# A change to a kernel

A Trainium2 kernel in Tile. Each change is traced through the code before it is run; then its result is given, and at the end why.

## The inputs

From the reference program:

~~~python
kernel_name = 'mk_macaron_d1_jaxref_r2_6da5e8'
~~~

The reference program's inputs, by name, type and shape:

~~~text
L0_attn_x: float32 [8, 1024, 512]
L0_attn_Wq: float32 [512, 512]
L0_attn_bq: float32 [512]
L0_attn_Wk: float32 [512, 512]
L0_attn_bk: float32 [512]
L0_attn_Wv: float32 [512, 512]
L0_attn_bv: float32 [512]
L0_attn_Wo: float32 [512, 512]
L0_attn_bo: float32 [512]
L0_ffn_w_router: float32 [512, 32]
L0_ffn_w_gate: float32 [32, 512, 512]
L0_ffn_w_up: float32 [32, 512, 512]
L0_ffn_w_down: float32 [32, 512, 512]
~~~

## The kernel

This version passes the check below. Parts that the changes do not touch are left out, as marked.

~~~python
import math
from contextlib import ExitStack
from types import SimpleNamespace
import numpy as np
import concourse.bass as bass
import concourse.tile as tile
from concourse import mybir
from concourse._compat import with_exitstack
from concourse.bass_types import dram_disjoint_views
from concourse.masks import make_identity, make_upper_triangular
F32 = mybir.dt.float32
I32 = mybir.dt.int32
BF16 = mybir.dt.bfloat16
AF = mybir.ActivationFunctionType
ALU = mybir.AluOpType
AX = mybir.AxisListType
PSUM = bass.MemoryType.PSUM
DRAM = bass.MemoryType.DRAM
P = 128
NHEAD = 16
HD = 32
EPS = 1e-5
CAPACITY_FACTOR = 1.25
G = 8
WAIT, PE, DVE = "wait", "pe", "dve"
def at_once(steps):
    while True:
        try:
            next(steps)
        except StopIteration as end:
            return end.value
def sorted_steps(widths):
    cuts = [r for r in range(len(widths)) if r == 0 or widths[r] != widths[r - 1]]
    return [(a, z, widths[a]) for a, z in zip(cuts, [*cuts[1:], len(widths)])]
class Block:
# ... lines 36 to 57 left out
    def constants(self, pool, w_router):
        nc = self.nc
        self.ident = pool.tile([P, P], F32, name="ident")
        make_identity(nc, self.ident)
        self.before = pool.tile([P, P], F32, name="before")
        make_upper_triangular(nc, self.before, val=1.0, diag=False)
        self.ones = pool.tile([P, P], F32, name="ones")
        nc.vector.memset(self.ones, 1.0)
        self.rev = pool.tile([P, G, self.E], F32, name="rev")
# ... lines 67 to 70 left out
        self.token = pool.tile([P, self.NT], F32, name="token")
# ... lines 72 to 75 left out
        self.w_router = pool.tile([P, self.KD, self.E], F32, name="w_router")
        nc.sync.dma_start(self.w_router, w_router.rearrange("(k p) e -> p k e", p=P))
        self.fold = pool.tile([P, self.E], F32, name="fold")
# ... lines 79 to 84 left out
        for n in (G // 2, G):
            self.going[n] = t = pool.tile([P, self.E, n + 1], F32, name=f"going{n}")
            nc.gpsimd.memset(t, 1.0)
            nc.gpsimd.memset(t[:, :, 0:1], 0.0)
        self.power = pool.tile([P, G], F32, name="power")
        nc.vector.memset(self.power, -0.5)
        NS, E, NB = self.NS, self.E, self.NB
        self.past, self.away, self.beyond = (
            pool.tile([P, self.NT], F32, name=name) for name in ("past", "away", "beyond")
        )
        for t, add in (
            (self.past, NS), (self.away, NS - E * P), (self.beyond, -self.T)
        ):
            nc.vector.tensor_scalar(t, self.token, float(add), None, ALU.add)
        R = NB * E
        self.own = pool.tile([R, E], F32, name="own")
        self.columns = pool.tile([R, R], F32, name="columns")
        self.number = pool.tile([E, 1], F32, name="number")
# ... lines 103 to 113 left out
        self.most = pool.tile([1, len(self.profiles) - 1, E], F32, name="most")
# ... lines 115 to 120 left out
        self.acts = [pool.tile([P, self.KF, self.C], F32, name=f"a{i}") for i in range(2)]
        for t in self.acts:
            nc.gpsimd.memset(t, 0.0)
    def stats(self, pool, mv, x):
        st = pool.tile([P, 6], F32, tag="bnst", bufs=4, name="st")
        self.nc.vector.bn_stats(st, x)
        self.nc.vector.bn_aggr(mv, st)
    def normalizing(self, pool, mv, to=None):
        nc, G = self.nc, mv.shape[1]
        r, n, r2, n2 = to or (
            pool.tile([P, G], F32, tag=name, name=name) for name in ("rstd", "nmr", "r2", "n2")
        )
        nc.vector.tensor_scalar(r, mv[:, :, 1], EPS, None, ALU.add)
        nc.gpsimd.tensor_tensor(r, r, self.power[:, 0:G], ALU.pow)
        yield WAIT, 2
        nc.vector.scalar_tensor_tensor(n, mv[:, :, 0], -1.0, r, ALU.mult, ALU.mult)
        nc.vector.tensor_scalar(r2, r, 0.5, 1.0, ALU.mult, ALU.add)
        nc.vector.tensor_scalar(n2, n, 0.5, None, ALU.mult)
        return r, n, r2, n2
    def normalize(self, h, x, by, j):
        r, n, _, _ = by
        self.nc.scalar.activation(
            h, x, AF.Identity, bias=n[:, j : j + 1], scale=r[:, j : j + 1]
        )
    def normalize_(self, h, x, by, j):
        r, n, _, _ = by
        self.nc.vector.tensor_scalar(
            h, x, r[:, j : j + 1], n[:, j : j + 1], ALU.mult, ALU.add
        )
    def rest(self, out, x, by, j, at=slice(0, P)):
        _, _, r2, n2 = by
        self.nc.vector.tensor_scalar(
            out, x, r2[at, j : j + 1], n2[at, j : j + 1], ALU.mult, ALU.add
        )
    def turned(self, psum, tag, x):
        tp = psum.tile([P, self.KD, P], F32, tag=tag, name="tp")
        for k in range(self.KD):
            self.nc.tensor.transpose(tp[:, k, :], x[:, k * P : (k + 1) * P], self.ident)
        return tp
    def transposed(self, psum, tag, out, x):
        self.copy(out, self.turned(psum, tag, x))
    def logits(self, hs, lg, pool, psum, tag, bufs=2, tags=None):
        xT = pool.tile([P, self.KD, 4 * P], F32, tag="xT", bufs=bufs, name="xT")
# ... lines 164 to 177 left out
    def routers(self, xT, lg, pool, psum, tag, bufs, apart=False):
# ... lines 179 to 181 left out
        pl = psum.tile([P, 4 * P], F32, tag=tag, name="pl")
# ... lines 183 to 189 left out
        parts = pool.tile(
# ... lines 191 to 195 left out
        lp = psum.tile([P, 4, E], F32, tag=tag, name="lp")
# ... lines 197 to 206 left out
    ):
        nc, E, C, G = self.nc, self.E, self.C, lg.shape[1]
        rev = self.rev[:, 0:G, :]
        def wide(name):
            return pool.tile([P, G, E], F32, tag=name, bufs=2 if apart else 1, name=name)
        deep = 4 if apart else 2
        def narrow(name, dtype=F32, bufs=2):
            return pool.tile([P, G], dtype, tag=name, bufs=bufs, name=name)
        def over_e(x):
            return x.unsqueeze(2).to_broadcast([P, G, E])
        token = self.token[:, t0 : t0 + G]
        ex = wide("ex")
        taken = pool.tile(
# ... lines 220 to 223 left out
        row = pool.tile([P, G, 2], F32, tag="row", bufs=deep, name="row")
# ... lines 225 to 235 left out
        run = pool.tile([P, E, G + 1], F32, tag=f"run{G}", bufs=2, name="run")
# ... lines 237 to 245 left out
        pp = psum.tile([P, E, G], F32, tag=tag, name="pp")
# ... lines 247 to 288 left out
    def front(self, pool, psum, x, rest, spare, carry, table, ranked):
# ... lines 290 to 293 left out
        mv = pool.tile([P, NT, 2], F32, name="mv", bufs=1)
        r, n = (pool.tile([P, NT], F32, name=name, bufs=1) for name in ("rstd", "nmr"))
        xs, lgs, xTs, work = {}, {}, {}, []
        state = SimpleNamespace(carry=carry, next=0)
        def load(t):
            xs[t // 4] = xq = pool.tile([P, 4, D], F32, tag="xq", bufs=7, name="xq")
            n = 4 if t else 1
            for j in range(0, 4, n):
                nc.sync.dma_start(
                    xq[:, j : j + n, :],
                    x[(t + j) * P : (t + j + n) * P, :].rearrange("(j p) d -> p j d", p=P),
                )
        def tile_of(t):
            return xs[t // 4][:, t % 4, :]
        def scaled(g):
            at = slice(starts[g], starts[g] + sizes[g])
            return self.normalizing(
                pool, mv[:, at, :], (r[:, at], n[:, at], rest[0][:, at], rest[1][:, at])
            )
        def routed(g):
            def counted(counts):
                state.carry = counts
                state.next += 1
                if state.next == len(sizes):
                    return ranked(counts)
            while state.next < g:
                yield WAIT, 1
            yield from self.route(
                starts[g], lgs[g], pool, psum, "lp", state.carry, table, spare, True, counted
            )
        def products(t):
            g = group[t]
            lg, at = lgs[g], t // 4 * 4 - starts[g]
            yield from self.routers(
                xTs.pop(t // 4), lg[:, at : at + 4, :], pool, psum, "lp", bufs=2, apart=True
            )
            if t + 1 == starts[g] + sizes[g]:
                work.append(routed(g))
        def advance():
            for steps in list(work):
                try:
                    while (next(steps) or (WAIT,))[0] != WAIT:
                        pass
                except StopIteration:
                    work.remove(steps)
# ... lines 339 to 341 left out
        for i in range(-ahead, NT + 2):
            if 0 <= (t := i + soon) < NT:
                hs[t] = pool.tile([P, D], F32, tag="h", bufs=soon + 2, name="h")
# ... lines 345 to 351 left out
            if 0 <= i < NT:
                g = group[i]
                if i == starts[g]:
                    lgs[g] = pool.tile([P, sizes[g], E], F32, tag="lg", bufs=3, name="lg")
                if i % 4 == 0:
                    xTs[i // 4] = pool.tile([P, KD, 4 * P], F32, tag="xT", bufs=3, name="xT")
# ... lines 358 to 371 left out
    def sorted(self, pool, psum, tag, counts):
        nc, E, R = self.nc, self.E, self.NB * self.E
        keys, mine = pool.tile([R, E], F32, name="keys"), pool.tile([R, E], F32, name="mine")
        key, rank = pool.tile([R, 1], F32, name="key"), pool.tile([R, 1], F32, name="rank")
        matrix = pool.tile([R, R], F32, name="matrix")
        order, arm = pool.tile([1, E], I32, name="order"), pool.tile([1, 1], I32, name="arm")
        pc = psum.tile([P, E], F32, tag=tag, name="pc")
# ... lines 379 to 387 left out
        def rest():
            pq = psum.tile([1, 2, E], F32, tag=tag, name="pq")
# ... lines 390 to 395 left out
            over = pool.tile([1, n, E], F32, name="over")
            some = pool.tile([1, n], F32, name="some")
            both = pool.tile([1, 1], F32, name="both")
# ... lines 399 to 405 left out
    def load(self, pool, order, r, weights, hold=None):
# ... lines 407 to 412 left out
        for name, w in zip(("wg", "wu", "wd"), weights):
            t = pool.tile([P, w.shape[1] // P, w.shape[2]], F32, tag=name, name=name)
# ... lines 415 to 419 left out
    def experts(self, table, ranks, src, dst, weights, loaded=None, others=None):
        nc, tc, E = self.nc, self.tc, self.E
        views = dram_disjoint_views(dst, E * self.NB + (self.NT if others else 0))
        F = mybir.EngineType
        matrix, order, arm = ranks
        which = nc.values_load(
            arm[0:1, 0:1], min_val=0, max_val=len(self.profiles) - 1,
            skip_runtime_bounds_check_because="a sum of so many comparisons",
        )
        for i in tc.Switch(which, len(self.profiles)):
            widths = self.profiles[i]
            with (
                tc.tile_pool(name="ew", bufs=2) as wp,
                tc.tile_pool(name="ea", bufs=2) as ap,
                tc.tile_pool(name="eps", bufs=2, space=PSUM) as ps,
                tc.manual_schedule(engines={F.PE, F.Activation, F.DVE, F.Pool}),
            ):
                expert = Expert(self, (wp, ap, ps), src, views, others)
                places = expert.places(table, matrix)
                next(places)
                now = expert.gather(0, widths[0])
                next(places, None)
                now.weights = loaded or self.load(wp, order, 0, weights, hold="wu")
                expert.begin(now)
# ... lines 444 to 456 left out
class Expert:
    def __init__(self, s, pools, src, views, others=None):
        self.s, self.nc, self.others = s, s.nc, others
        self.wp, self.ap, self.ps = pools
        self.src, self.views = src, views
    def places(self, table, matrix):
        nc, s, ap, n = self.nc, self.s, self.ap, self.s.last
        E, R = s.E, s.NB * s.E
        self.come, self.go = (
            ap.tile([P, R], I32, tag=name, bufs=1, name=name) for name in ("come", "go")
        )
        ids, self.gates = (
            ap.tile([P, R], F32, tag=name, bufs=1, name=name) for name in ("ids", "gates")
        )
        self.matrix = matrix
        self.rows = rows = ap.tile([R, P, 2], F32, tag="slots", bufs=1, name="slots")
        nc.sync.dma_start(rows, table[0 : s.NS, :].rearrange("(r s) c -> r s c", s=P))
        nc.vector.tensor_copy(rows[R - E : R, n:P, :], rows[R - E : R, 0:n, :])
        for i, at in enumerate((ids, self.gates)):
            pt = self.ps.tile([P, R], F32, tag="tp", name="pt")
            nc.tensor.matmul(pt, rows[:, :, i], matrix, start=True, stop=True)
            if i == 0:
                nc.vector.tensor_scalar(self.come, pt, float(s.T - 1), None, ALU.min)
# ... lines 480 to 487 left out
    def parts(self, width):
        s = self.s
        return 1 if width <= (s.NB - 1) * P else 4 if width <= s.quarter else 2
    def quarters(self, widths):
        nc, s, ap = self.nc, self.s, self.ap
        E, R, n = s.E, s.NB * s.E, P // 4
        few = [r for r, width in enumerate(widths) if self.parts(width) == 4]
        if not few:
            return
        assert few == list(range(few[0], few[-1] + 1)) and few[0] > 4
        last = slice(R - E, R)
        at = slice(R - E + few[0], R - E + few[-1] + 1)
        rows = ap.tile([R, 4, n * 2], F32, tag="four", bufs=1, name="four")
# ... lines 501 to 507 left out
        for i in range(2):
            pt = self.ps.tile([P, len(few)], F32, tag="tp", name="pt")
            nc.tensor.matmul(
                pt, rows[last, :, i], self.matrix[last, at], start=True, stop=True
            )
# ... lines 513 to 521 left out
    def begin(self, to):
        nc, s, ap = self.nc, self.s, self.ap
        to.mv = ap.tile([P, to.NB, 2], F32, tag="mv", name="mv")
        to.by = [
            ap.tile([P, to.NB], F32, tag=name, name=name) for name in ("rstd", "nmr", "r2", "n2")
        ]
        to.b = ap.tile([P, s.NB, s.D], F32, tag="b", name="b")
        to.bT = ap.tile([P, s.KD, s.C], F32, tag="bT", name="bT")
        steps = []
        for i in range(to.NB):
            at = slice(i, i + 1)
            s.stats(ap, to.mv[:, i, :], to.x[:, i, :])
            steps.append(s.normalizing(ap, to.mv[:, at, :], [t[:, at] for t in to.by]))
            next(steps[i])
            if i:
# ... lines 537 to 539 left out
        tps = [
            self.ps.tile([P, s.NB * P], F32, tag=tag, name="tp") for tag in ("tp", "up", "tp", "up")
        ]
        C = min(to.NB * P, s.C)
        for i in range(to.NB):
            s.normalize(to.b[:, i, :], to.x[:, i, :], to.by, i)
            for k, tp in enumerate(tps):
                nc.tensor.transpose(
                    tp[:, i * P : (i + 1) * P], to.b[:, i, k * P : (k + 1) * P], s.ident
                )
        for k, tp in enumerate(tps):
            (nc.scalar.copy if k % 2 else nc.vector.tensor_copy)(to.bT[:, k, 0:C], tp[:, 0:C])
        self.rests(to)
    def gather(self, r, width):
        nc, s = self.nc, self.s
        NB = -(-width // P)
        x = self.ap.tile([P, s.NB, s.D], F32, tag="x", bufs=3, name="x")
        for i in range(NB):
            nc.gpsimd.indirect_dma_start(
                out=x[:, i, :], out_offset=None, in_=self.src,
                in_offset=bass.IndirectOffsetOnAxis(
                    ap=self.come[:, i * s.E + r : i * s.E + r + 1], axis=0
                ),
            )
        return SimpleNamespace(r=r, width=width, NB=NB, x=x)
    def fetch_others(self, r):
        s = self.s
        n = s.NT // s.E
        x = self.ap.tile([P, n, s.D], F32, tag="all", name="all")
        self.nc.sync.dma_start(
            x, self.src[r * n * P : (r + 1) * n * P, :].rearrange("(j p) d -> p j d", p=P)
        )
        return x
    def put_others(self, r, x):
        s, (scale, shift, spare) = self.s, self.others
        n = s.NT // s.E
        for j in range(n):
# ... lines 577 to 586 left out
    def measure(self, to):
        to.mv = self.ap.tile([P, to.NB, 2], F32, tag="mv", name="mv")
        for i in range(to.NB):
            self.s.stats(self.ap, to.mv[:, i, :], to.x[:, i, :])
        to.steps = self.s.normalizing(self.ap, to.mv)
        next(to.steps)
    def scales(self, to):
        to.by = at_once(to.steps)
    def normalize(self, to):
        to.b = self.ap.tile([P, self.s.NB, self.s.D], F32, tag="b", name="b")
        for i in range(to.NB):
            self.s.normalize(to.b[:, i, :], to.x[:, i, :], to.by, i)
    def rests(self, to):
# ... lines 600 to 602 left out
        if parts > 1:
            n, d = P // parts, s.D // parts
            to.rest = self.ap.tile([P, s.D // 2], F32, tag="rest", name="rest")
# ... lines 606 to 611 left out
    def transpose(self, to, ks):
        nc, s = self.nc, self.s
        C = min(to.NB * P, s.C)
        if 0 in ks:
            to.bT = self.ap.tile([P, s.KD, s.C], F32, tag="bT", name="bT")
        for k in ks:
            tp = self.ps.tile([P, to.NB * P], F32, tag="tp", name="tp")
            for i in range(to.NB):
                nc.tensor.transpose(
                    tp[:, i * P : (i + 1) * P], to.b[:, i, k * P : (k + 1) * P], s.ident
                )
            nc.vector.tensor_copy(to.bT[:, k, 0:C], tp[:, 0:C])
    def gated(self, to, f):
        nc, s, width = self.nc, self.s, to.width
        gp, up = (
            self.ps.tile([P, width], F32, tag=name, name=name) for name in ("gp", "up")
        )
        for acc, w in zip((gp, up), to.weights):
            for k in range(s.KD):
                nc.tensor.matmul(
                    acc, w[:, k, f * P : (f + 1) * P], to.bT[:, k, 0:width],
                    start=(k == 0), stop=(k == s.KD - 1),
                )
        sg = self.ap.tile([P, s.C], F32, tag="sg", name="sg")
        nc.scalar.activation(sg[:, 0:width], gp, AF.Silu)
        return sg[:, 0:width], up
    def feed(self, now, following, after):
# ... lines 639 to 641 left out
        a, wd = s.acts[now.r % 2], now.weights[2]
        others = self.fetch_others(now.r) if self.others else None
        if following:
            self.measure(following)
        later = after and after()
        for f in range(KF):
            sg, up = self.gated(now, f)
            if following and f == 0:
                self.scales(following)
                self.normalize(following)
            nc.vector.tensor_tensor(a[:, f, 0 : now.width], sg, up, ALU.mult)
            if following and f == 1:
                self.rests(following)
        if others:
            self.put_others(now.r, others)
        for i in range(now.NB):
            if following and i < 2:
                self.transpose(following, range(i * s.KD // 2, (i + 1) * s.KD // 2))
            yp = self.ps.tile([P, s.D], F32, tag="yp", name="yp")
            ys = self.ap.tile([P, s.D], F32, tag="ys", bufs=3, name="ys")
# ... lines 662 to 664 left out
            if i < s.NB - 1:
                for f in range(KF):
                    nc.tensor.matmul(
                        yp, a[:, f, i * P : (i + 1) * P], wd[:, f, :],
                        start=(f == 0), stop=(f == KF - 1),
                    )
                nc.vector.scalar_tensor_tensor(ys, yp, gate, now.x[:, i, :], ALU.mult, ALU.add)
            else:
                for f in range(KF):
                    for c in range(parts):
                        nc.tensor.matmul(
                            yp[c * n : (c + 1) * n, 0:part], a[:, f, i * P : i * P + n],
                            wd[:, f, c * part : (c + 1) * part],
# ... lines 678 to 689 left out
class Sides:
    def __init__(self, take):
        self.take = take
    def tile(self, shape, dtype, tag=None, name=None):
        assert dtype == F32
        n = int(np.prod(shape[1:]))
        bank = self.take()[0 : shape[0], 0:n]
        if len(shape) == 2:
            return bank
        return bank.rearrange("p (a b) -> p a b", a=shape[1])
class Attention:
    SLOTS = 16
    def __init__(
        self, s, L, B, x1, x2, out, table, inverse, zero, ranking, weights, biases, cos, sin
    ):
# ... lines 705 to 708 left out
        self.inverse, self.ranking = inverse, ranking
        self.done = set()
        self.there = set()
        self.routed = 0
        self.weights, self.biases, self.cos, self.sin = weights, biases, cos, sin
# ... lines 714 to 720 left out
    def start(self, task, rank=2):
        entry = [task, None, 0, rank]
        self.queue(entry)
        self.advance(entry)
    def queue(self, entry):
        self.tasks.insert(sum(other[3] <= entry[3] for other in self.tasks), entry)
    def product(self):
        if entry := self.ready(PE):
            self.tasks.remove(entry)
            self.queue(entry)
            self.advance(entry)
    def advance(self, entry):
        try:
            kind, n = next(entry[0])
        except StopIteration:
            self.tasks.remove(entry)
            return
        entry[1:3] = (kind, self.now + n) if kind == WAIT else (kind, n)
    def ready(self, kind):
        for entry in self.tasks:
            if entry[1] == kind and (kind != WAIT or entry[2] <= self.now):
                return entry
        return None
    def step(self, share, most=2.4):
        self.credit = min(self.credit + share, max(share, most))
        for entry in list(self.tasks):
            while entry in self.tasks:
                if entry[1] == WAIT and entry[2] <= self.now:
                    self.advance(entry)
                elif entry[1] == DVE and self.credit >= entry[2]:
                    self.credit -= entry[2]
                    self.advance(entry)
                else:
                    break
    def finish(self):
        while self.tasks:
            self.now += 1
            self.step(100)
            while self.ready(PE):
                self.product()
    def pair(self, place):
        return self.places[place]
    def apart(self):
        seen = {t.tensor.name: [] for t in self.places}
        for inst in self.nc.cur_bb.bb.instructions:
            used = {}
            for o in (*getattr(inst, "outs", ()), *getattr(inst, "ins", ())):
                name = getattr(getattr(o, "tensor", None), "name", None)
                if name in seen:
                    bank = 1024 if o.dtype == BF16 else 512
                    at = o.offset % (2 * bank)
                    to = at + sum(step * (n - 1) for step, n in list(o.ap)[1:])
                    used.setdefault(name, set()).update(range(at // bank, to // bank + 1))
            for name, banks in used.items():
                past = seen[name]
                if len(banks) == 1:
                    for other, there in past:
                        if other.engine != inst.engine and len(there) == 1 and there != banks:
                            self.tc.declare_no_dep(inst, other, reason="two banks of one pair")
                past.append((inst, banks))
                whole = [n for n, (_, there) in enumerate(past) if len(there) == 2]
                if len(whole) > 1:
                    del past[: whole[-2]]
    def take(self):
        if self.spare is not None:
            return self.spare.pop(0)
        if not self.loose:
            t = self.pair(self.round % 4)
            self.round += 1
            self.loose = [t[:, 0, :], t[:, 1, :]]
        return self.loose.pop(0)
    def group(self, lo, hi, bank, tiled):
        self.piece = (lo, hi, bank, tiled)
        try:
            next(self.half)
        except StopIteration:
            self.half = None
    def whole(self, f):
        self.piece = (0, 512, self.take(), False)
        at_once(f())
    def chain(self, terms):
        lo, hi, acc, tiled = self.piece
        w = HD if tiled else P
        for i, (one, two) in enumerate(terms):
            for a in range(0, P, w):
                self.nc.tensor.matmul(
                    acc[a : a + w, lo:hi], one[:, a : a + w], two[:, lo:hi],
                    start=(i == 0), stop=(i == len(terms) - 1),
                )
        return lo, hi, acc
    def stage(self, top, sum_, fill, begin, whole=False):
        self.loose = []
        for i in range(self.SLOTS):
# ... lines 814 to 817 left out
            b, d, a, c = self.roles
            side = self.pair(b if top and sum_ else d if top else c)
            weigh = i % 2 == 0 and self.behind
            first, second = (side[:, (i + n) % 2, :] for n in range(2))
            self.spare = [first]
# ... lines 823 to 825 left out
            if sum_:
                self.behind.append((*sum_, i, self.prs))
            if self.half:
                assert i not in fill
                self.group(P, 512, second, False)
            elif i in fill:
                self.half = fill[i]()
                if whole:
                    self.group(0, 512, second, False)
                else:
                    self.group(0, P, second, bool(weigh))
            if not (top and sum_ or self.half or i in fill):
                self.spare.append(second)
            for _ in list(self.spare):
                self.product()
            self.step(2.0)
            self.roles = [d, a, b, c]
        self.spare = None
    def last_sums(self):
        if self.behind:
            self.weighed(self.take())
    def run(self):
        nc, tc = self.nc, self.tc
        F, KD = mybir.EngineType, self.KD
        with (
            tc.tile_pool(name="bw", bufs=1) as wp,
            tc.tile_pool(name="b", bufs=2) as pool,
            tc.tile_pool(name="bps", bufs=1, space=PSUM) as pairs,
        ):
            self.pool, self.pairs, self.psum = pool, pairs, Sides(self.take)
            self.places = [pairs.tile([P, 2, 512], F32, name=f"s{n}") for n in range(4)]
            self.constants(wp)
            with tc.manual_schedule(engines={F.PE, F.Activation, F.DVE, F.Pool}):
                self.s.copy = nc.vector.tensor_copy
                later = self.opening()
                units = [(b, c) for b in range(self.B) for c in range(KD)]
                for i, (b, c) in enumerate(units):
                    self.stage(
                        (b, c), units[i - 1] if i else None, self.fill(b, c, later),
                        self.begin(b, c), whole=(i == 0),
                    )
                b = self.B - 1
                self.stage(
                    None, units[-1], dict(zip((9, 10, 11, 12), self.output(b, 0))),
                    {13: [(2, self.finished(b, 0))]}, whole=True,
                )
                self.last_sums()
                for f in self.output(b, 1):
                    self.whole(f)
                    self.now += 1
                    self.step(100)
                    self.product()
                self.start(self.finished(b, 1, self.ranked))
# ... lines 879 to 881 left out
    def begin(self, b, c):
        tasks = {}
        if c == 0 and b + 1 < self.B:
            tasks[1] = [(1, self.prepare(b + 1, 0, 3))]
        if c == 1 and b > 0:
            tasks[2] = [(0, self.loaded(3))]
        if c == 2:
# ... lines 889 to 898 left out
    def fill(self, b, c, ahead):
# ... lines 900 to 904 left out
        if c == 0:
            v, self.v_groups = self.v_groups[:4], self.v_groups[4:]
            return dict(zip((0, 2, 4, 6, 8, 10, 12, 14), qk + v))
        first, others = [], []
        if c == 1:
            first = self.v_groups
# ... lines 911 to 913 left out
        if c == 3:
            if b + 1 < self.B:
                self.v_groups = self.values(b + 1)
                others, self.v_groups = self.v_groups[:3], self.v_groups[3:]
        else:
            others, self.o_groups = self.o_groups[:3], self.o_groups[3:]
        return (
            dict(zip((0,), first)) | dict(zip((2, 4, 8, 12), qk)) | dict(zip((6, 10, 14), others))
        )
    def following(self, b, c):
        return (b, c + 1) if c + 1 < self.KD else (b + 1, 0)
    def constants(self, wp):
        nc, s, KD, L = self.nc, self.s, self.KD, self.L
        bq, bk, bv, _ = self.biases
        self.cs, self.sn = (a.rearrange("p k c -> p (k c)")[:, 0:L] for a in s.acts)
        self.bias = wp.tile([P, 3, KD], F32, name="bias")
        for i, a in enumerate((bq, bk, bv)):
            nc.sync.dma_start(self.bias[:, i, :], a)
        self.scale = 1.0 / math.sqrt(HD)
# ... lines 933 to 935 left out
        self.turn = self.pool.tile([P, P], F32, tag="xT", bufs=1, name="turn")
# ... lines 937 to 940 left out
        self.ident16 = wp.tile([P, P], BF16, name="ident16")
        nc.vector.tensor_copy(self.ident16, s.ident)
        self.ones16 = wp.tile([P, P], BF16, name="ones16")
        nc.vector.memset(self.ones16, 1.0)
        self.pieces = [wp.tile([P, 4, 4, HD], BF16, name=f"pieces{i}") for i in range(2)]
        for t in self.pieces:
            nc.vector.memset(t, 0.0)
        self.bo16 = wp.tile([P, s.D], BF16, name="bo16")
        nc.gpsimd.memset(self.bo16, 0.0)
    def load(self, which):
        self.w_vo = self.pool.tile([P, self.KD, self.s.D], F32, tag="wvo", bufs=1, name="wvo")
        self.nc.sync.dma_start(
            self.w_vo, self.weights[which].rearrange("(k p) e -> p k e", p=P)
        )
    def loaded(self, which):
        self.load(which)
        if which == 3 and not self.biased:
            self.biased = True
            yield from self.output_bias()
    def output_bias(self):
        nc, pool, KD, D = self.nc, self.pool, self.KD, self.s.D
        bo = pool.tile([P, D], F32, tag="xr", name="bo")[0:1, :]
# ... lines 963 to 965 left out
        pb = self.psum.tile([P, D], F32, tag="m", name="pb")[0:1, :]
        for k in range(KD):
            nc.tensor.matmul(
                pb, self.bias[:, 2, k : k + 1], self.w_vo[:, k, :],
                start=(k == 0), stop=(k == KD - 1),
            )
        nc.vector.tensor_tensor(bo, bo, pb, ALU.add)
        piece = pool.tile([P, D], BF16, tag="rs", name="piece")[0:1, :]
# ... lines 974 to 978 left out
    def prepare(self, b, half, later):
        nc, s, pool, D = self.nc, self.s, self.pool, self.s.D
        while half and (b, 0) not in self.there:
            yield WAIT, 1
        xs = []
        for j in range(4):
            t = b * self.LT + half * 4 + j
            x = pool.tile([P, D], F32, tag="xt", bufs=4, name="xt")
            nc.sync.dma_start(x, self.x1[t * P : (t + 1) * P, :])
            xs.append(x)
        yield WAIT, 1
        since = self.now
        mv = pool.tile([P, 4, 2], F32, tag="mv", name="mv")
        for j, x in enumerate(xs):
            yield DVE, 0.9
            s.stats(pool, mv[:, j, :], x)
# ... lines 995 to 997 left out
        self.hT[b, half] = hT = pool.tile([P, self.KD, 4 * P], F32, tag="hT", bufs=3, name="hT")
        for j, x in enumerate(xs):
            yield DVE, 0.5
            s.normalize_(x, x, by, j)
            yield PE, 0.6
            s.transposed(self.psum, "m", hT[:, :, j * P : (j + 1) * P], x)
        self.there.add((b, half))
    def opening(self):
        nc, s, pool, psum = self.nc, self.s, self.pool, self.psum
        def fetch(half):
            xs = []
            for j in range(4):
                t = half * 4 + j
                tag, bufs = (("xt", 4), ("oT", 10))[half]
                x = pool.tile([P, s.D], F32, tag=tag, bufs=bufs, name="xt")
                nc.sync.dma_start(x, self.x1[t * P : (t + 1) * P, :])
                xs.append(x)
            return xs
        xs = [fetch(0)]
# ... lines 1017 to 1019 left out
        nc.sync.dma_start(self.sn, self.sin)
        xs.append(fetch(1))
        bys, steps = [], []
        for half in range(2):
            mv = pool.tile([P, 4, 2], F32, tag="mv", name="mv")
            by = [
                pool.tile([P, 4], F32, tag=name, name=name) for name in ("rstd", "nmr", "r2", "n2")
            ]
            bys.append((mv, by))
            self.hT[0, half] = pool.tile(
                [P, self.KD, 4 * P], F32, tag="hT", bufs=3, name="hT"
            )
        def measure(half, j):
            mv, by = bys[half]
            at = slice(j, j + 1)
            s.stats(pool, mv[:, j, :], xs[half][j])
            steps.append(s.normalizing(pool, mv[:, at, :], [t[:, at] for t in by]))
            next(steps[-1])
            if len(steps) > 1:
                at_once(steps[-2])
        def normalize(half, j):
            x = xs[half][j]
            s.normalize(x, x, bys[half][1], j)
        def turn(half, j):
            tp = s.turned(psum, None, xs[half][j])
            copy = nc.vector.tensor_copy if j % 2 else nc.scalar.copy
            copy(self.hT[0, half][:, :, j * P : (j + 1) * P], tp)
# ... lines 1047 to 1051 left out
        for j in range(4):
            if j == 3:
                normalize(0, j)
            turn(0, j)
        self.there.add((0, 0))
        q0, k0, k1, q1 = self.project(0, 0, True)
        for j in range(4):
            measure(1, j)
        at_once(steps[-1])
        self.whole(k0)
        for j in range(4):
            normalize(1, j)
        self.whole(q0)
        self.now += 1
        self.step(100)
        for j in range(4):
            turn(1, j)
        self.there.add((0, 1))
        self.whole(k1)
        self.load(2)
        self.finish()
        return [q1]
    def load_qk(self, which, b, c):
        if b == self.B:
            return
        self.w_qk[which, b, c] = w = self.pool.tile(
            [P, self.KD, P], F32, tag=f"w{which}", bufs=2 - which, name="wqk"
        )
        self.nc.sync.dma_start(
            w, self.weights[which][:, c * P : (c + 1) * P].rearrange("(k p) e -> p k e", p=P)
        )
    def project(self, b, c, first=False):
# ... lines 1084 to 1089 left out
        for which, n in ((0, 0), (1, 0), (1, 1), (0, 1)):
            def group(n=n, which=which):
                assert (b, n) in self.there, (b, c, n)
                if n == 0:
                    name = "qk"[which]
                    dst[which] = pool.tile([P, self.L], F32, tag=name, bufs=3, name=name)
                raw = pool.tile([P, 512], F32, tag="raw", name="raw")
                early, w = first and (n == 0 or which == 1), self.w_qk[which, b, c]
                while True:
                    lo, hi, acc = self.chain(
# ... lines 1100 to 1116 left out
                self.start(at(dst[which], b, c, which, n, raw), rank=0)
            work.append(group)
        return work
    def turned(self, dst, b, c, which, n, raw):
        nc, pool = self.nc, self.pool
        cols = slice(n * 512, (n + 1) * 512)
        yield WAIT, 1
        rot = self.psum.tile([P, 512], F32, tag=f"s{which}", name="rot")
        nc.tensor.matmul(rot, self.turn, raw, start=True, stop=True)
        away = pool.tile([P, 512], F32, tag="rot", name="rot")
        nc.vector.tensor_tensor(away, rot, self.sn[:, cols], ALU.mult)
        nc.gpsimd.tensor_tensor(raw, raw, self.cs[:, cols], ALU.mult)
        nc.vector.tensor_tensor(dst[:, cols], raw, away, ALU.add)
        yield from self.moved(dst, b, c, which, n)
    def moved(self, dst, b, c, which, n):
        nc, pool = self.nc, self.pool
        cols = slice(n * 512, (n + 1) * 512)
        if which == 0:
            while self.now < self.until.get(n, 0):
                yield WAIT, 1
            self.swapped[b, c, n] = t = pool.tile([P, 512], F32, tag="swapped", name="swapped")
            places = [(h, h ^ 1) for h in range(P // HD)]
        else:
            if n == 0:
                self.cross[b, c] = pool.tile([P, 512], F32, tag="cross", name="cross")
            t = self.cross[b, c]
            places = [(h ^ n, h ^ 1 ^ n) for h in (0, 2)]
        for to, of in places:
# ... lines 1145 to 1148 left out
    def rotated(self, dst, b, c, which, n, raw):
        nc, pool = self.nc, self.pool
        cols = slice(n * 512, (n + 1) * 512)
        rot = pool.tile([P, 512], F32, tag="rot", name="rot")
# ... lines 1153 to 1164 left out
    def values(self, b):
# ... lines 1166 to 1168 left out
        for t in range(LT):
            def group(t=t):
                v = self.pool.tile([P, D], F32, tag="v", bufs=12, name="v")
                hT, at = self.hT[b, t // 4], t % 4 * P
                while True:
                    lo, hi, acc = self.chain(
                        [(hT[:, k, at : at + P], self.w_vo[:, k, :]) for k in range(KD)]
                    )
                    nc.vector.tensor_copy(v[:, lo:hi], acc[:, lo:hi])
                    if hi == D:
                        break
                    yield
                self.v[b][t] = v
            work.append(group)
        return work
    def scores(self, i, top, sum_):
# ... lines 1185 to 1188 left out
        if sum_:
# ... lines 1190 to 1200 left out
            for pair, sb in sbs:
# ... lines 1202 to 1207 left out
                self.prs[pair] = pr = pool.tile([P, 2, 512], F32, tag="pr", bufs=6, name="pr")
# ... lines 1209 to 1213 left out
        if top:
# ... lines 1215 to 1218 left out
            if i % 8 == 0:
                self.held = {
                    name: pool.tile([P, 4, n], F32, tag=name, name=name)
# ... lines 1222 to 1249 left out
    def rows_of(self, b, c, g, nm, se):
# ... lines 1251 to 1253 left out
        over = pool.tile([P, 4, 4], F32, tag="sum", name="sum")
        for pair, total in se.items():
# ... lines 1256 to 1263 left out
        bank = self.psum.tile([P, 512], F32, name="tp16")
# ... lines 1265 to 1272 left out
        self.mrow[b, c, g] = row = pool.tile([P, 512], BF16, tag="mrow", name="mrow")
        nc.vector.tensor_copy(row, tp.rearrange("p t q -> p (t q)"))
        few = pool.tile([16, P], F32, tag="few", bufs=1, name="few")
# ... lines 1276 to 1279 left out
        self.over[b, c, g] = d = pool.tile([P, 512], F32, tag="d", name="d")
# ... lines 1281 to 1284 left out
    def weighed(self, po):
        nc, LT, behind = self.nc, self.LT, self.behind
        self.behind = []
        b, c, i, _ = behind[0]
        n, t = divmod(i, LT)
        for j, (_, _, _, prs) in enumerate(behind):
# ... lines 1291 to 1296 left out
        if t == 0:
            self.oT[b, c, n] = oT = self.pool.tile([P, 512], F32, tag="oT", bufs=10, name="oT")
# ... lines 1299 to 1304 left out
    def output(self, b, half):
# ... lines 1306 to 1309 left out
        for j in range(4):
            def group(j=j):
                if j == 0:
                    self.mv[b, half] = pool.tile([P, 4, 2], F32, tag="mv3", name="mv3")
                t = b * self.LT + half * 4 + j
                tag, bufs = ("xt", 4) if last and not half else ("oT", 10) if last else ("xr", 2)
                x = pool.tile([P, D], F32, tag=tag, bufs=bufs, name="xr")
# ... lines 1317 to 1332 left out
    def measured(self, mv, x):
        yield DVE, 0.9
        self.s.stats(self.pool, mv, x)
    def ranked(self, counts):
        self.ranks, steps = self.s.sorted(self.ranking, self.psum, "m", counts)
        return steps
    def finished(self, b, half, counted=None):
# ... lines 1340 to 1346 left out
        def fetch(j):
            x = pool.tile([P, D], F32, tag="h3", name="h3")
            nc.sync.dma_start(x, self.x2[(first + j) * P : (first + j + 1) * P, :])
            return x
        def put(j, x, apply):
            rest = pool.tile([P, D], F32, tag="rs", name="rs")
            apply(rest, x)
            nc.sync.dma_start(self.out[(first + j) * P : (first + j + 1) * P, :], rest)
        def rows():
            xs = [fetch(0)]
            yield WAIT, 2
            for j in range(4):
                if j < 3:
                    xs.append(fetch(j + 1))
                yield DVE, 1.0
                put(j, xs[j], lambda rest, x: s.rest(rest, x, by, j))
                s.normalize_(xs[j], xs[j], by, j)
                yield xs[j]
        def put_kept(j):
            _, _, r2, n2 = by
            put(
                j, self.kept[half][j], lambda rest, x: nc.scalar.activation(
                    rest, x, AF.Identity, bias=n2[:, j : j + 1], scale=r2[:, j : j + 1]
                )
            )
        def last_rows():
# ... lines 1373 to 1375 left out
            for j, x in enumerate(self.kept[half]):
                tag, bufs = ("xt", 4) if half else ("h3", 2)
                h = pool.tile([P, D], F32, tag=tag, bufs=bufs, name="h3")
# ... lines 1379 to 1385 left out
        lg = pool.tile([P, 4, s.E], F32, tag="lg", name="lg")
# ... lines 1387 to 1405 left out
):
    nc = tc.nc
    B, L, D = x.shape
    E, _, F = w_gate.shape
    T = B * L
    s = Block(nc, tc, T, D, E, F)
    NT, NG = s.NT, s.NT // G
    dram = ctx.enter_context(tc.tile_pool(name="dram", bufs=1, space=DRAM))
    x1 = nc.dram_tensor("first_rows", [T, D], F32, kind="Internal").ap()
    x2 = dram.tile([T, D], F32, name="x2")
    tables = [dram.tile([s.NS + T, 2], F32, name=f"table{i}") for i in range(2)]
    inverse = [dram.tile([P // HD, 512], F32, name=f"inverse{i}") for i in range(2)]
    const = ctx.enter_context(tc.tile_pool(name="const", bufs=1))
    s.constants(const, w_router)
    zero = const.tile([P, E], F32, name="zero")
    nc.vector.memset(zero, 0.0)
    rest = [const.tile([P, NT], F32, name=f"rest{i}") for i in range(2)]
    spare = const.tile([P, NT], I32, name="spare")
    weights = (w_gate, w_up, w_down)
    ranking = ctx.enter_context(tc.tile_pool(name="ranking", bufs=1))
    xf = x.rearrange("b l d -> (b l) d")
    of = out.rearrange("b l d -> (b l) d")
    F_ = mybir.EngineType
    first = ExitStack()
    et = first.enter_context(tc.tile_pool(name="et", bufs=1))
    with (
        tc.tile_pool(name="a", bufs=2) as pool,
        tc.tile_pool(name="aps", bufs=4, space=PSUM) as psum,
        tc.manual_schedule(engines={F_.PE, F_.Activation, F_.DVE, F_.Pool}),
    ):
        none = pool.tile([P, s.NS // P, 2], F32, tag="none", bufs=1, name="none")
# ... lines 1437 to 1443 left out
        def ranked(counts):
            found, steps = s.sorted(ranking, psum, "lp", counts)
            ranks.extend(found)
            return steps
# ... lines 1448 to 1457 left out
def rope(L):
    f = np.float32
    inv = f(1.0) / np.power(f(10000.0), np.arange(0, HD, 2, dtype=f) / f(HD))
    freqs = inv[:, None] * np.arange(L, dtype=f)[None, :]
    c, s = np.cos(freqs).astype(f), np.sin(freqs).astype(f)
    return np.tile(np.concatenate([c, c]), (P // HD, 1)), np.tile(
        np.concatenate([-s, s]), (P // HD, 1)
    )
def kernel(**inputs):
# ... lines 1467 to 1479 left out
    for name, a in given.items():
        a = np.ascontiguousarray(a)
        arrays[f"in_{name}"] = a
        args[name] = nc.dram_tensor(
            f"in_{name}", a.shape, mybir.dt.from_np(a.dtype), kind="ExternalInput"
        ).ap()
    out = nc.dram_tensor("out", x.shape, F32, kind="ExternalOutput").ap()
# ... lines 1487 to 1491 left out
~~~

## The check

Each version is built for the chip and then run in the instruction-level simulator with its race detector on. The run must end, and the outputs must be finite and agree with the reference within bounds. A version can fail by a data race, a semaphore race, a deadlock, NaN or inf, wrong values, a read of memory that it has not written, or a refusal by the build. The simulator fills memory that was never written with NaN and refuses most reads of bytes that still belong to an earlier tile. Tile gives a tile its slot at its first write; tiles of one tag take their slots in the order in which the code first writes them, while other ready work may be reordered; a deadlock over slots is found when the kernel is built.

## Change 1, to the kernel above

~~~diff
--- before.py
+++ after.py
@@ -765,7 +765,8 @@
         for inst in self.nc.cur_bb.bb.instructions:
             used = {}
             for o in (*getattr(inst, "outs", ()), *getattr(inst, "ins", ())):
-                name = getattr(getattr(o, "tensor", None), "name", None)
+                o = getattr(o, "bass_ap", None)
+                name = o.tensor.name if o is not None else None
                 if name in seen:
                     bank = 1024 if o.dtype == BF16 else 512
                     at = o.offset % (2 * bank)
~~~

### Trace

1. The diff has one hunk, in `Attention.apart`. For each operand of each instruction, the name used to come from `o.tensor.name`. Now `o` is rebound to `o.bass_ap`, or None, and the name comes from `o.tensor.name`. The later lines `o.dtype`, `o.offset` and `list(o.ap)[1:]` therefore read the rebound object. The buffers concerned are the four PSUM pairs `s0` to `s3`, each `[P, 2, 512]` F32. No tile, tag, shape, semaphore or engine instruction changes.

2. Can the new lines raise an exception? An operand without `bass_ap` gives `o = None`, so `name = None`. `seen` is keyed by `t.tensor.name` strings, so `None in seen` is false and the body that would use `o.dtype` is skipped. An operand with a `bass_ap` needs a `.tensor.name`. An access pattern holds a tensor handle with a name, an offset and a `[step, count]` list, which are the fields read here. That closes without an error, provided `bass_ap` is such a pattern. The printed lines do not show its class.

3. Two cases follow. In case (a), operands have no `bass_ap`. `used` stays empty, no `declare_no_dep` is issued, and every dependency stays. Any extra ordering between two banks of a pair costs time. Such edges run from later to earlier instructions in traced order, so they make no cycle with edges that also follow that order. In case (b), operands carry `bass_ap`. The declarations are then made from its fields, perhaps for the first time, so their truth has to be tested.

4. Bank arithmetic for F32: a row has 1024 elements and `bank = 512`. `t[:, 0, :]` has offset 0, so `at = 0`, `to = 511` and the banks are {0}. `t[:, 1, :]` has offset 512, `to = 1023`, giving {1}. The whole pair `[[1024,128],[512,2],[1,512]]` gives `to = 512 + 511 = 1023`, so {0, 1}.

5. Can a start partition other than 0 spoil this? `chain` writes `acc[a : a + w, lo:hi]` with `a = 32, 64, 96` when tiled. The offset is `a * 1024 + bank start + lo`, and modulo 1024 the partition part vanishes. For `a = 96`, bank 1, columns 0:128, `at = 512`, `to = 639`, giving {1}. For the second piece, 128:512, `at = 640`, `to = 1023`, again {1}. The skipped first dimension is the partition dimension, consistent with the Trainium skill's statement that an operand's partitions come from dim 0 alone.

6. Rearranged banks: `Sides.tile` slices `[0:shape[0], 0:n]` and may split `p (a b)`. For `tp` with `[P, 4, 128]`, steps 128 and 1 give `3*128 + 127 = 511`, within one bank. A `[P, E]` tile is a prefix of one bank. For a BF16 view the row is 2048 elements and `bank = 1024`, so a view of bank 1 at offset 1024 gives {1}. The building of the `tp16` view is left out. If it had another tensor name it would not be in `seen`, and its dependencies would stay.

7. Does the loop release a pair that shares a bank? It requires `len(banks) == 1`, `len(there) == 1` and `there != banks`, with different engines. An instruction using both banks through several operands merges them with `update`, gets length 2 and is never released. Matmul into bank 0 by PE beside an ACT read of bank 1 is released. The Trainium skill states that a collision needs the same bank and quadrant, and that different banks run clean. The physical accesses are disjoint.

8. Can pruning lose a needed edge? `del past[: whole[-2]]` only forgets candidates for release. With whole accesses at indices 5 and 9, entries 0 to 4 go; that can leave more dependencies, never fewer.

9. Can a released edge have carried another edge transitively? Sequence: PE writes bank 0 (A), DVE touches bank 1 (B), ACT reads bank 0 (C). Dropping C–B is safe if C–A is recorded itself, and unsafe if the tracker kept only the last accessor of the whole tensor. Deps are described as bank-level, with any same-bank pair of two engines within a tensor serialized, so A–C stands as its own edge. The time at which `apart` is called is left out, and the builder's reduction of edges is not printed. This stays a residual risk.

10. Reuse of slots: the four pairs are allocated once with `bufs=1` and held for the pool, so no release moves. SBUF results keep their own tracked dependencies, since the declaration names only pairs of instructions. Could one released pair also share an SBUF tile, such as PE reading `hT` that ACT writes while the banks differ? If PE transposes into bank 0 and ACT copies bank 1 into an SBUF operand of that very matmul, the declaration would name a real SBUF dependency too. Here `turn` copies from PSUM to `hT`, and `chain` reads `hT` into another bank, perhaps of the same pair. Whether the declaration overrides such a real data edge depends on the builder, which no printed line decides. The reason text speaks only of banks.

11. Weighing: case (a) is safe. In case (b) the bank sets are exact. The riskiest newly unordered access is a copy from one bank beside a matmul into its neighbour, closed by `there != banks` with both lengths 1. The forecast is a pass, with a data race through an over-wide declaration (steps 9 and 10) as the main alternative.

Verdict before the run: it passes the check (chance of passing: 66 in 100).

### Result

The version failed with a data race.

~~~text
RaceCondition: Single-core race (core 0)
WRITE(raw_22238) without proper synchronization with prior op READ(raw_22238) which is PE instruction #2296, but this WRITE is only synchronized with PE instructions through #2295.
Prior Instruction I-22248 :  PE Matmult out=[dt.float32@s2_22030_set+512:[[1024, 128], [1, 512]]] in=[dt.float32@raw_22238_set:[[512, 128], [1, 512]], dt.float32@turn_22037_set:[[128, 128], [1, 128]]] start_tensor_calc=True stop_tensor_calc=True tile_size=(128, 128) tile_position=(0, 0)  update:S[PE_49]++1
Current Instruction I-22243 : ACT Activation wait:S[PE_49]>=2373 out=[dt.float32@raw_22238_set:[[512, 128], [1, 512]]] in=[dt.float32@s2_22030_set:[[1024, 128], [1, 512]], dt.float32@bias_22032_set+4:[[12, 128], [1, 1]], 1, 0] func=ActivationFunctionType.Identity  update:S[Activation_49]++1
~~~

## Trying a fix

Step 10 raised the right question and left it open: matmul I-22248, PE #2296, reads `raw_22238` and writes `s2` at +512; Activation I-22243 writes `raw_22238` and reads `s2`'s other bank, waiting only through #2295. A release must require no conflict outside the pairs.

~~~diff
--- before.py
+++ after.py
@@ -764,6 +764,7 @@
         seen = {t.tensor.name: [] for t in self.places}
         for inst in self.nc.cur_bb.bb.instructions:
-            used = {}
-            for o in (*getattr(inst, "outs", ()), *getattr(inst, "ins", ())):
+            used, made, met = {}, set(), set()
+            outs = list(getattr(inst, "outs", ()))
+            for k, o in enumerate((*outs, *getattr(inst, "ins", ()))):
                 o = getattr(o, "bass_ap", None)
                 name = o.tensor.name if o is not None else None
@@ -773,12 +774,18 @@
                     to = at + sum(step * (n - 1) for step, n in list(o.ap)[1:])
                     used.setdefault(name, set()).update(range(at // bank, to // bank + 1))
+                elif name is not None:
+                    met.add(name)
+                    if k < len(outs):
+                        made.add(name)
             for name, banks in used.items():
                 past = seen[name]
                 if len(banks) == 1:
-                    for other, there in past:
+                    for other, there, wrote, touched in past:
+                        if made & touched or met & wrote:
+                            continue
                         if other.engine != inst.engine and len(there) == 1 and there != banks:
                             self.tc.declare_no_dep(inst, other, reason="two banks of one pair")
-                past.append((inst, banks))
-                whole = [n for n, (_, there) in enumerate(past) if len(there) == 2]
+                past.append((inst, banks, made, met))
+                whole = [n for n, (_, there, _, _) in enumerate(past) if len(there) == 2]
                 if len(whole) > 1:
                     del past[: whole[-2]]
~~~

The matmul's `met` and the Activation's `wrote` both hold the name of `raw`, so that pair is no longer released and the read waits for the write. Pairs without a common written tensor keep their release. No tile or byte is added, and extra edges follow traced order. The remaining risk is an ordering that another edge carried, such as reuse of a slot under a new tile name or step 9's transitive case; a pass is somewhat likelier than not. Chance of passing: 66 in 100.

The patched version passed the check.

The pass bears out the cause: with the `raw` edge kept, the race is gone, and no further fault showed; the patched version was not run on a chip. The patch cures the fault. It gives up the release of pairs whose shared written tensor is used in disjoint parts, since `made` and `met` hold names without ranges. Reuse of a slot under a new tile name is still not compared. Nor is a conflict in another of the four PSUM pairs, because the `elif` keeps their names out of `made` and `met`; whether any released instructions meet in that way is not printed.

## Why change 1 failed

`declare_no_dep(inst, other, ...)` names two instructions and no tensor, so every dependency between them must be false or kept by another ordering, SBUF included. Before the change the lookup through `o.tensor` probably found no name, and every edge stood. The Trainium skill's architecture page says that engines run in parallel and that unsynchronised access to the same memory is a real hazard. A chip could feed the rotation stale `raw` data (not run).

The trace in hindsight. Step 10 raised the right question and then left it open, so it did not yet find the fault. Its second sentence, "SBUF results keep their own tracked dependencies, since the declaration names only pairs of instructions", draws the wrong conclusion: a declaration that names only instructions cannot spare one tensor among their operands. The step then tried only `turn`, `hT` and `chain`, and left the matter to the builder. The printed `turned` gives a direct pair: it takes a new bank by `self.psum.tile`, then multiplies `raw`, which the projection group has allocated and whose write only the message shows. `take` can hand out `t[:, 0, :]` and then `t[:, 1, :]` of one pair, so the producer of `raw` and its consumer can use opposite banks.

Step 7 ended with "The physical accesses are disjoint", which holds for PSUM only; the instructions' SBUF operands were never compared. Step 11 then named `there != banks` as the closing line, though it says nothing about `raw`. The bank arithmetic in steps 4 and 5 holds. The transitive-edge doubt of step 9 applies to the patched version too, where no fault was reported.

To carry over. When a change makes a loop of `declare_no_dep` calls take effect, compare all operands of each released pair, SBUF included. Disjoint PSUM banks do not justify dropping the edge if one instruction writes bytes elsewhere that the other reads or writes, and nothing else orders the two.
